# A change to a kernel

A Trainium2 kernel in raw Bass. Each change is traced through the code before it is run; then its result is given, and at the end why.

## The inputs

The reference program's inputs, by name, type and shape:

~~~text
x: float32 [12500, 32]
src: int32 [200000]
dst: int32 [200000]
edge_attr_10: float32 [200000, 10]
edge_attr_3: float32 [200000, 3]
edge_weight: float32 [200000]
L0_gnn_attn_w: float32 [64]
L1_gnn_w: float32 [4, 32, 32]
L1_gnn_fc_w: float32 [1, 64]
L1_gnn_fc_b: float32 [1]
L1_gnn_bias: float32 [32]
L2_gnn_W1: float32 [10, 16]
L2_gnn_W2: float32 [16, 896]
L3_gnn_W1: float32 [64, 32]
L3_gnn_b1: float32 [32]
L3_gnn_gamma1: float32 [32]
L3_gnn_beta1: float32 [32]
L3_gnn_W2: float32 [32, 32]
L3_gnn_b2: float32 [32]
L3_gnn_gamma2: float32 [32]
L3_gnn_beta2: float32 [32]
~~~

## The kernel

This version passes the check below. Parts that the changes do not touch are left out, as marked.

~~~python
import math
from contextlib import ExitStack
import concourse.bass as bass
from concourse import mybir
ALU = mybir.AluOpType
ACT = mybir.ActivationFunctionType
AX = mybir.AxisListType
F32 = mybir.dt.float32
BF16 = mybir.dt.bfloat16
I32 = mybir.dt.int32
P = 128
N, E, D = 12500, 200000, 32
EC = 1568
# ... lines 14 to 19 left out
SG = 28
STAGES = EC // SG
RT = 16
NEG = -3.0e38
# ... lines 24 to 29 left out
class Phase:
# ... lines 31 to 37 left out
    def ps(self, name, shape, dt=F32):
        return self.stack.enter_context(self.nc.psum_tensor(f"{self.name}_{name}", shape, dt))
    def sem(self, name):
        s = self.nc.alloc_semaphore(f"{self.name}_{name}")
        self.sems.append(s)
        return s
# ... lines 44 to 48 left out
class Steps:
    def __init__(self, eng, sem):
        self.eng, self.sem, self.n, self.base = eng, sem, 0, 0
    def did(self, ins):
        ins.then_inc(self.sem, 1)
# ... lines 54 to 56 left out
    def step(self, ins):
        self.did(ins)
# ... lines 59 to 124 left out
def load_keys(nc, K):
    with phase(nc, "keys") as ph:
# ... lines 127 to 134 left out
        pt = [ph.ps(f"pt{i}", [112, 2, P]) for i in range(2)]
        s_in, s_own, s_tr, s_ev, s_out, s_m = (ph.sem(x) for x in ("in", "own", "tr", "ev", "out", "m"))
        with nc.Block() as block:
# ... lines 138 to 149 left out
            def _(v):
# ... lines 151 to 167 left out
                for b in range(14):
                    v.wait_ge(s_tr, b + 1)
# ... lines 170 to 172 left out
            def _(pe):
                pe.wait_ge(s_own, 11)
                for b in range(14):
# ... lines 176 to 178 left out
                    pe.transpose(pt[b % 2][:, 1, :], hi_f[:, 112 * b:112 * b + 112], K.ident[:]).then_inc(s_tr, 1)
def one_hots(v, K, out_lo, out_hi, lo, hi, col):
    v_lo = lo[:, bass.ds(col, RT)].unsqueeze(2).to_broadcast([P, RT, P])
    v_hi = hi[:, bass.ds(col, RT)].unsqueeze(2).to_broadcast([P, RT, HI])
    lane = K.lane_b[:].unsqueeze(1).to_broadcast([P, RT, P])
# ... lines 184 to 186 left out
class Histogram:
    def __init__(self, nc, K, ph, name, lo, hi, start_out, end_out, start_sb):
        self.nc, self.K, self.ph, self.name, self.lo, self.hi, self.start_out, self.end_out, self.start_sb = nc, K, ph, name, lo, hi, start_out, end_out, start_sb
        self.oh_lo = [ph.sb(f"{name}_oh_lo{k}", [P, RT, P], BF16) for k in range(2)]
        self.oh_hi = [ph.sb(f"{name}_oh_hi{k}", [P, RT, HI], BF16) for k in range(2)]
        self.cnt = ph.ps(f"{name}_cnt", [HI, P])
        self.off = ph.ps(f"{name}_off", [HI, 1])
# ... lines 194 to 200 left out
        self.s_zero, self.s_cnt, self.s_own, self.s_tot, self.s_off, self.s_done, self.s_out = (
            ph.sem(f"{name}_{x}") for x in ("zero", "cnt", "own", "tot", "off", "done", "out"))
    def vector(self, v):
        S = self
# ... lines 205 to 224 left out
        S = self
# ... lines 226 to 238 left out
        S = self
# ... lines 240 to 243 left out
class Ranks:
    def __init__(self, nc, K, ph, hist):
        self.nc, self.K, self.ph, self.hist = nc, K, ph, hist
# ... lines 247 to 251 left out
        self.before = ph.sb("rk_before", [P, 2 * RT])
        self.own = ph.sb("rk_own", [P, 2 * RT])
        self.run_sb = [ph.sb(f"rk_run_sb{k}", [HI, P]) for k in range(2)]
        self.run = ph.ps("rk_run", [HI, P])
        self.look = [ph.ps(f"rk_look{k}", [P, P]) for k in range(2)]
        names = ("oh", "used", "rows", "rows_used")
        self.s_oh, self.s_used, self.s_rows, self.s_rows_used = ([ph.sem(f"rk_{x}{k}") for k in range(2)] for x in names)
        self.s_run, self.s_copied, self.s_look, self.s_read, self.s_own, self.s_junk = (
            ph.sem(f"rk_{x}") for x in ("run", "copied", "look", "read", "own", "junk"))
    def vector(self, v):
        S, K = self, self.K
# ... lines 263 to 267 left out
        with v.Fori(0, EC // RT // 2) as i:
            st.loop(i, 2)
            for k in range(2):
# ... lines 271 to 277 left out
                for j in range(RT):
                    c = k * RT + j
                    v.wait_ge(S.s_junk, i * (2 * RT) + c + 1)
                    v.scalar_tensor_tensor(out=S.junk[j % 2][:], in0=S.krow[k][:, j * P:(j + 1) * P],
                                           scalar=K.src_f[:, bass.ds(col + j, 1)], in1=K.tri[:],
                                           op0=ALU.is_equal, op1=ALU.mult,
                                           accum_out=S.own[:, c:c + 1]).then_inc(S.s_junk, 1)
                    v.wait_ge(S.s_look, i * (2 * RT) + c + 1)
                    v.tensor_tensor_reduce(out=S.junk[2 + j % 2][:], in0=S.look[j % 2][:], in1=S.oh_lo[k][:, j, :],
                                           scale=1.0, scalar=0.0, op0=ALU.mult, op1=ALU.add,
# ... lines 288 to 290 left out
                st.step(v.tensor_tensor(K.pos[:, bass.ds(col, RT)], S.before[:, k * RT:k * RT + RT],
                                        S.own[:, k * RT:k * RT + RT], ALU.add))
# ... lines 293 to 295 left out
        S, K = self, self.K
# ... lines 297 to 315 left out
        self.nc, self.K, self.ph, self.table, self.width, self.idx = nc, K, ph, table, width, idx
# ... lines 317 to 319 left out
        self.s_ix, self.s_rows, self.s_out, self.s_free = ([ph.sem(f"g_{x}{k}") for k in range(2)] for x in names)
    def gpsimd(self, g):
        S = self
# ... lines 323 to 332 left out
def store_gathered(G, sp, out, attn):
# ... lines 334 to 337 left out
    def turn(i, last):
        for k in range(2):
# ... lines 340 to 343 left out
            sp.dma_start(attn[:, bass.ds(t * SG, SG)].unsqueeze(2), G.st[k][:, :, w - 1:w],
# ... lines 345 to 353 left out
def sort_and_gather(nc, K):
    with phase(nc, "sort") as ph:
# ... lines 356 to 361 left out
        s_z, s_zero = ph.sem("z"), ph.sem("zeroed")
        with nc.Block() as block:
# ... lines 364 to 370 left out
            def _(v):
                v.memset(zero[:], 0.0).then_inc(s_z, 1)
# ... lines 373 to 381 left out
            def _(act):
                act.wait_ge(s_z, 1)
# ... lines 384 to 397 left out
    S = rk
# ... lines 399 to 417 left out
def layernorm(v, act, ph, K, sems):
    s_own, s_var, s_std = sems
# ... lines 420 to 423 left out
    def wide(a):
        return a[:].unsqueeze(2).to_broadcast([P, NC_, D])
# ... lines 426 to 437 left out
    def scalar(act):
        act.wait_ge(s_var, 1)
        act.activation(std[:], var[:], ACT.Sqrt, bias=eps[:, 0:1], scale=1.0 / D).then_inc(s_std, 1)
    return vector, scalar
def table0(nc, K):
    with phase(nc, "t0") as ph:
# ... lines 444 to 446 left out
        s_w, s_tab, s_out = ph.sem("w"), ph.sem("tab"), ph.sem("out")
        sems = ph.sem("own"), ph.sem("var"), ph.sem("std")
        vec, sca = layernorm(None, None, ph, K, sems)
        with nc.Block() as block:
# ... lines 451 to 457 left out
            def _(v):
# ... lines 459 to 463 left out
                for s, out in ((0, tab[:, :, D]), (1, K.b0[:])):
                    w = aw[:, s * D:(s + 1) * D].unsqueeze(1).to_broadcast([P, NC_, D])
# ... lines 466 to 481 left out
def places(nc, K, O, start, end):
    with phase(nc, f"pl_{O.name}") as ph:
        a, b, t, spare = (ph.sb(x, [P, NC_]) for x in "abts")
        spare_i = ph.sb("spare_i", [P, NC_], I32)
        s_in, s_own, s_io = ph.sem("in"), ph.sem("own"), ph.sem("io")
# ... lines 487 to 507 left out
def carries(nc, K, O):
    with phase(nc, f"ca_{O.name}") as ph:
# ... lines 510 to 512 left out
        pt = ph.ps("pt", [P, P])
        s_own, s_wide, s_t = ph.sem("own"), ph.sem("wide"), ph.sem("t")
        with nc.Block() as block:
            @block.vector
            def _(v):
# ... lines 518 to 528 left out
                v.tensor_copy(wide[:], lead[:, EC - 1:EC].to_broadcast([P, P])).then_inc(s_wide, 1)
# ... lines 530 to 537 left out
def mend_and_read(nc, K, name, O, rows, W, ends, op, out):
    pieces = [(a, min(a + 64, W)) for a in range(0, W, 64)]
    with phase(nc, name) as ph:
        full = [ph.sb(f"full{a}", [b - a, P + 1]) for a, b in pieces]
        carry, row = ph.sb("carry", [P, W]), ph.sb("row", [P, W])
        pt = ph.ps("pt", [64, P])
        pc = ph.ps("pc", [P, W])
        s_t, s_own, s_full, s_c, s_row, s_mended, s_back, s_out = (
            ph.sem(x) for x in ("t", "own", "full", "c", "row", "mended", "back", "out"))
        with nc.Block() as block:
# ... lines 548 to 558 left out
            def _(v):
                st = Steps(v, s_own)
                for n, (a, b) in enumerate(pieces):
                    st.step(v.memset(full[n][:, 0:1], 0.0))
                    v.wait_ge(s_t, n + 1)
                    if op == ALU.add:
                        ins = v.tensor_tensor_scan(full[n][:, 1:P + 1], O.span[0:b - a, :], pt[0:b - a, :], 0.0, ALU.mult, ALU.add)
                    else:
                        ins = v.tensor_tensor_scan(full[n][:, 1:P + 1], O.span_neg[0:b - a, :], pt[0:b - a, :], NEG, ALU.add, ALU.max)
                    ins.then_inc(s_full, 1)
# ... lines 569 to 599 left out
def max_scan(nc, K, name, O, vals, rows, W, ends):
    with phase(nc, name) as ph:
        neg = ph.sb("neg", [P, EC])
        m = ph.sb("m", [P, EC, W])
        s_own, s_m, s_out = ph.sem("own"), ph.sem("m"), ph.sem("out")
# ... lines 605 to 619 left out
def bound(nc, K, name, b, top, out, W, slope):
    with phase(nc, name) as ph:
        t = ph.sb("t", [P, NC_, W])
        s_own = ph.sem("own")
# ... lines 624 to 631 left out
def exponentials(nc, K, name, O, vals, fill, init, W, slope, ex):
    HC = EC // 2
    with phase(nc, name) as ph:
# ... lines 635 to 637 left out
        s_in, s_own, s_e, s_ex, s_f = (ph.sem(x) for x in ("in", "own", "e", "ex", "f"))
# ... lines 639 to 676 left out
def weighted_sums(nc, K, name, O, rows, Win, ex, W, out, CH):
    WO = W * (D + 1)
    with phase(nc, name) as ph:
        inp = [ph.sb(f"in{k}", [P, CH, Win]) for k in range(2)]
        acc = [ph.sb(f"acc{k}", [P, CH, WO]) for k in range(2)]
        s_in, s_used, s_acc, s_out, s_free = ([ph.sem(f"{x}{k}") for k in range(2)] for x in ("in", "used", "acc", "out", "free"))
        s_own = ph.sem("own")
        pairs = EC // CH // 2
        with nc.Block() as block:
# ... lines 686 to 693 left out
            def _(v):
# ... lines 695 to 698 left out
                with v.Fori(0, pairs) as i:
                    st.loop(i, 4 * W + 2 * WO)
                    for k in range(2):
# ... lines 702 to 704 left out
                        for h in range(W):
                            x = ex[:, h, bass.ds(col, CH)]
                            st.did(v.tensor_tensor(acc[k][:, :, h * D:(h + 1) * D], inp[k][:, :, 0:D],
                                                   x.unsqueeze(2).to_broadcast([P, CH, D]), ALU.mult))
# ... lines 709 to 729 left out
def permute(nc, K, name, O, fill, init, W, WO, out):
    with phase(nc, name) as ph:
# ... lines 732 to 735 left out
        s_own = ph.sem("own")
# ... lines 737 to 767 left out
                        v.sem_inc(s_buf[k], 1)
                    st.end_loop(pairs)
            @block.gpsimd
            def _(g):
                with g.Fori(0, pairs) as i:
                    for k in range(2):
                        g.wait_ge(s_buf[k], i + 1)
                        g.wait_ge(s_in[k], 32 * i + 32)
                        g.nop(nofuse=True)
                        for j in range(SG):
                            g.indirect_dma_start(out, bass.IndirectOffsetOnAxis(ap=ix[k][:, j:j + 1], axis=0),
                                                 buf[k][:, j, :], None).then_inc(s_put[k], 16)
            @block.scalar
            def _(act):
                for k in range(2):
                    act.sem_inc(s_free[k], 1)
                with act.Fori(0, pairs) as i:
                    for k in range(2):
                        act.wait_ge(s_put[k], (16 * SG) * i + 16 * SG)
                        act.sem_inc(s_free[k], 1)
def store_pos(nc, K):
    with phase(nc, "pos") as ph:
        t = ph.sb("t", [P, EC], I32)
        s_t, s_out = ph.sem("t"), ph.sem("out")
        with nc.Block() as block:
            @block.vector
            def _(v):
                v.tensor_copy(t[:], K.pos[:]).then_inc(s_t, 1)
            @block.sync
            def _(sp):
                sp.wait_ge(s_t, 1)
                sp.dma_start(K.pos_i.rearrange("(p c) -> p c", p=P), t[:]).then_inc(s_out, 16)
                sp.wait_ge(s_out, 16)
def unpack(nc, K, rows, W, vals):
    CH = 196
    with phase(nc, "unpack") as ph:
        inp = [ph.sb(f"in{k}", [P, CH, W]) for k in range(2)]
        key = ph.sb("key", [P, EC])
        prev = ph.sb("prev", [P, 1])
        s_in, s_a, s_v = ([ph.sem(f"{x}{k}") for k in range(2)] for x in ("in", "a", "v"))
        s_own, s_prev, s_key = ph.sem("own"), ph.sem("prev"), ph.sem("key")
        pairs = EC // CH // 2
        with nc.Block() as block:
            @block.sync
            def _(sp):
                with sp.Fori(0, pairs) as i:
                    for k in range(2):
                        sp.wait_ge(s_a[k], i + 1)
                        sp.wait_ge(s_v[k], i + 1)
                        sp.dma_start(inp[k][:].rearrange("p c w -> p (c w)"),
                                     rows.rearrange("(p c) w -> p (c w)", p=P)[:, bass.ds((i * 2 + k) * (CH * W), CH * W)]).then_inc(s_in[k], 16)
                sp.wait_ge(s_key, 1)
                sp.dma_start(prev[1:P, :], key[0:P - 1, EC - 1:EC]).then_inc(s_prev, 16)
            @block.scalar
            def _(act):
                for k in range(2):
                    act.sem_inc(s_a[k], 1)
                with act.Fori(0, pairs) as i:
                    for k in range(2):
                        col = (i * 2 + k) * CH
                        act.wait_ge(s_in[k], 16 * i + 16)
                        for h in range(HEADS):
                            last = act.copy(vals[:, h, bass.ds(col, CH)], inp[k][:, :, D + h])
                        last.then_inc(s_a[k], 1)
            @block.vector
            def _(v):
                st = Steps(v, s_own)
                for k in range(2):
                    v.sem_inc(s_v[k], 1)
                st.step(v.memset(prev[:], -1.0))
                with v.Fori(0, pairs) as i:
                    for k in range(2):
                        v.wait_ge(s_in[k], 16 * i + 16)
                        v.tensor_copy(key[:, bass.ds((i * 2 + k) * CH, CH)], inp[k][:, :, W - 1]).then_inc(s_v[k], 1)
                v.wait_ge(s_v[1], pairs + 1)
                v.wait_ge(s_v[0], pairs + 1)
                v.sem_inc(s_key, 1)
                st.did(v.tensor_copy(K.o_s.first_i[:], key[:, 0:1]))
                st.did(v.tensor_tensor(K.keep_s[:, 1:EC], key[:, 1:EC], key[:, 0:EC - 1], ALU.is_equal))
                v.wait_ge(s_prev, 16)
                st.did(v.tensor_tensor(K.keep_s[:, 0:1], key[:, 0:1], prev[:], ALU.is_equal))
                st.settle()
MUL, MOUT, KH = 16, 8, 16
FW = 96
NOUT = 48
TANH_GAIN = 1.593
INV_SQRT3 = 0.5773502691896258
PW_S, PW_V = 0.17677669529663687, 0.25
def edge_weights(nc, K, wall):
    c0 = math.sqrt(2.0) / math.sqrt(10.0) / 4.0
    r32 = math.sqrt(1.5)
    with phase(nc, "wall") as ph:
        a = ph.sb("a", [32, 3, KH, MOUT])
        b = ph.sb("b", [48, 2, KH, MOUT])
        ao = ph.sb("ao", [32, 3, MOUT, KH])
        bo = ph.sb("bo", [48, MOUT, KH])
        cc = ph.sb("cc", [32, 1])
        s_z, s_in, s_own, s_done, s_out = (ph.sem(x) for x in ("z", "in", "own", "done", "out"))
        W2 = K.in_W2.rearrange("k (i u w) -> i u k w", i=7, u=MUL)
        with nc.Block() as block:
            @block.sync
            def _(sp):
                for r, parts in enumerate(((0, 2, 4), (1, 3, 6))):
                    for n, i in enumerate(parts):
                        sp.dma_start(a[16 * r:16 * r + 16, n, :, :], W2[i]).then_inc(s_in, 16)
                for r in range(3):
                    for n, i in enumerate((5, 6)):
                        sp.dma_start(b[16 * r:16 * r + 16, n, :, :], W2[i]).then_inc(s_in, 16)
                sp.wait_ge(s_z, 1)
                sp.wait_ge(s_done, 1)
                out = wall[:, 0:NOUT * KH].rearrange("p (o k) -> p o k", k=KH)
                sp.dma_start(out[0:32, 0:24, :], ao[:].rearrange("p n w k -> p (n w) k")).then_inc(s_out, 16)
                v = out[:, 24:48, :].rearrange("p (w i) k -> p w i k", i=3)
                for i in range(3):
                    sp.dma_start(v[32 + 16 * i:48 + 16 * i, :, i, :], bo[16 * i:16 * i + 16, :, :]).then_inc(s_out, 16)
                sp.dma_start(wall[80:90, NOUT * KH:], K.in_W1).then_inc(s_out, 16)
                sp.wait_ge(s_out, 80)
            @block.vector
            def _(v):
                st = Steps(v, s_own)
                v.memset(wall[:], 0.0).then_inc(s_z, 1)
                st.step(v.memset(cc[:], r32 * PW_V * c0))
                st.step(v.memset(cc[0:16, :], PW_V * c0))
                v.wait_ge(s_in, 16 * 12)
                st.did(v.tensor_scalar(ao[:, 0:2, :, :], a[:, 0:2, :, :].rearrange("p n k w -> p n w k"), PW_S * c0, None, ALU.mult))
                st.did(v.tensor_scalar(ao[:, 2, :, :], a[:, 2, :, :].rearrange("p k w -> p w k"), cc[:, 0:1], None, ALU.mult))
                st.did(v.tensor_scalar(b[:, 0, :, :], b[:, 0, :, :], INV_SQRT3 * PW_V * c0, None, ALU.mult))
                st.step(v.tensor_scalar(b[:, 1, :, :], b[:, 1, :, :], r32 / 3 * PW_V * c0, None, ALU.mult))
                st.step(v.tensor_tensor(bo[:], b[:, 0, :, :].rearrange("p k w -> p w k"), b[:, 1, :, :].rearrange("p k w -> p w k"), ALU.subtract))
                v.sem_inc(s_done, 1)
def unit_vectors(nc, K, n, gain):
    with phase(nc, "unit") as ph:
        sq = ph.sb("sq", [P, EC, 3])
        ln, zero = ph.sb("ln", [P, EC]), ph.sb("zero", [P, 1])
        s_in, s_own, s_a, s_b = (ph.sem(x) for x in ("in", "own", "a", "b"))
        with nc.Block() as block:
            @block.sync
            def _(sp):
                sp.dma_start(n.rearrange("p c w -> p (c w)"), K.vec.rearrange("(p c) -> p c", p=P)).then_inc(s_in, 16)
                sp.dma_start(gain, K.nrm.rearrange("(p c) -> p c", p=P)).then_inc(s_in, 16)
            @block.vector
            def _(v):
                st = Steps(v, s_own)
                st.did(v.memset(zero[:], 0.0))
                v.wait_ge(s_in, 32)
                st.step(v.tensor_tensor(sq[:], n, n, ALU.mult))
                st.step(v.tensor_reduce(ln[:], sq[:], AX.X, ALU.add))
                v.sem_inc(s_a, 1)
                st.did(v.tensor_scalar(gain, gain, TANH_GAIN, None, ALU.mult))
                v.wait_ge(s_b, 1)
                st.step(v.reciprocal(ln[:], ln[:]))
                st.step(v.tensor_tensor(n, n, ln[:].unsqueeze(2).to_broadcast([P, EC, 3]), ALU.mult))
            @block.scalar
            def _(act):
                act.wait_ge(s_a, 1)
                act.activation(ln[:], ln[:], ACT.Sqrt, bias=zero[:, 0:1]).then_inc(s_b, 1)
def edge_network(nc, K, O, table, fill, init, wall, n, gain, out):
    with phase(nc, "net") as ph:
        G = Gather(nc, K, ph, table, D, K.src)
        hd = [ph.sb(f"hd{k}", [P, SG, D]) for k in range(2)]
        F = [ph.sb(f"F{k}", [P, SG, FW]) for k in range(2)]
        t3 = ph.sb("t3", [P, SG, 16, 3])
        fT = [ph.sb(f"fT{k}", [FW, P]) for k in range(2)]
        hk = [ph.sb(f"hk{k}", [P, KH]) for k in range(2)]
        pr = [ph.sb(f"pr{k}", [P, 2, NOUT, KH]) for k in range(2)]
        o = ph.sb("o", [P, SG, NOUT])
        u3 = ph.sb("u3", [P, SG, MOUT, 3])
        res = [ph.sb(f"res{k}", [P, SG, D]) for k in range(2)]
        last = ph.sb("last", [P, D])
        pf = [ph.ps(f"pf{k}", [FW, P]) for k in range(2)]
# ... lines 938 to 947 stand in the diff
                turn(i, 1, True)
            turn(pairs - 1, 0, True)
            turn(pairs - 1, 1, False)
        def following(i, k):
            return (i, 1) if k == 0 else (i + 1, 0)
        with nc.Block() as block:
            @block.gpsimd
            def _(g):
                G.gpsimd(g)
            @block.sync
            def _(sp):
                def load(i, k):
                    t = i * 2 + k
                    sp.wait_ge(s_cp[k], i + 1)
                    sp.dma_start(hd[k][:].rearrange("p c w -> p (c w)"),
                                 fill[0:EP, :].rearrange("(p c) w -> p (c w)", p=P)[:, bass.ds(t * (SG * D), SG * D)]).then_inc(s_in[k], 16)
                    G.load_index(sp, k, t)
                    sp.sem_inc(G.s_free[k], 1)
                    sp.wait_ge(s_Fu[k], i + 1)
                    sp.dma_start(F[k][:, :, 80:90], K.emb.rearrange("(p c w) -> p c w", p=P, w=10)[:, bass.ds(t * SG, SG), :]).then_inc(s_emb[k], 16)
                def store(i, k):
                    sp.wait_ge(s_res[k], i + 1)
                    sp.dma_start(out[0:EP, :].rearrange("(p c) w -> p (c w)", p=P)[:, bass.ds((i * 2 + k) * (SG * D), SG * D)],
                                 res[k][:].rearrange("p c w -> p (c w)")).then_inc(s_out[k], 16)
                    sp.wait_ge(s_out[k], 16 * i + 16)
                    sp.sem_inc(s_free[k], 1)
                sp.wait_ge(s_z, 1)
                for k in range(2):
                    load(0, k)
                with sp.Fori(0, pairs - 1) as i:
                    for k in range(2):
                        load(i + 1, k)
                        store(i, k)
                for k in range(2):
                    store(pairs - 1, k)
            @block.vector
            def _(v):
                st = Steps(v, s_own)
                for k in range(2):
                    st.did(v.memset(F[k][:], 0.0))
                st.step(v.tensor_copy(last[:], init))
                v.sem_inc(s_z, 1)
                st.step(v.memset(res[1][:, SG - 1, :], 0.0))
                def hold(i, k):
                    col = (i * 2 + k) * SG
                    v.wait_ge(s_in[k], 16 * i + 16)
                    for c in range(D):
                        st.did(v.tensor_tensor_scan(hd[k][:, :, c], O.keep[:, bass.ds(col, SG)], hd[k][:, :, c],
                                                    last[:, c:c + 1], ALU.mult, ALU.add))
                    st.settle()
                    st.step(v.tensor_copy(last[:], hd[k][:, SG - 1, :]))
                    v.sem_inc(s_xs[k], 1)
                def dots(i, k):
                    col = (i * 2 + k) * SG
                    v.wait_ge(s_cp[k], i + 2)
                    nn = n[:, bass.ds(col, SG), :].unsqueeze(2).to_broadcast([P, SG, 16, 3])
                    st.step(v.tensor_tensor(t3[:], F[k][:, :, 32:80].rearrange("p c (i u) -> p c u i", i=3), nn, ALU.mult))
                    st.step(v.tensor_reduce(F[k][:, :, 16:32], t3[:], AX.X, ALU.add))
                    v.sem_inc(s_F[k], 1)
                def columns(i, k):
                    for j in range(0, SG + 2, 2):
                        b = (j // 2) % 2
                        if j < SG:
                            q2 = i * SG + k * (SG // 2) + j // 2
                            v.wait_ge(s_red, q2 + 1)
# ... lines 1013 to 1023 stand in the diff
                def outputs(i, k):
                    t = i * 2 + k
                    col = t * SG
                    nn = n[:, bass.ds(col, SG), :].unsqueeze(2).to_broadcast([P, SG, MOUT, 3])
                    cw = o[:, :, 16:24].unsqueeze(3).to_broadcast([P, SG, MOUT, 3])
                    vv = o[:, :, 24:48].rearrange("p c (w i) -> p c w i", i=3)
                    st.step(v.tensor_tensor(u3[:], cw, nn, ALU.mult))
                    st.step(v.tensor_tensor(vv, vv, u3[:], ALU.add))
                    gg = gain[:, bass.ds(col, SG)].unsqueeze(2)
                    v.wait_ge(s_tanh, t + 1)
                    v.wait_ge(s_free[k], i + 1)
                    gt = o[:, :, 8:16].unsqueeze(3).to_broadcast([P, SG, MOUT, 3])
                    st.did(v.tensor_tensor(res[k][:, :, 0:8], o[:, :, 0:8], gg.to_broadcast([P, SG, 8]), ALU.mult))
                    st.step(v.tensor_tensor(o[:, :, 8:16], o[:, :, 8:16], gg.to_broadcast([P, SG, 8]), ALU.mult))
                    st.step(v.tensor_tensor(res[k][:, :, 8:32].rearrange("p c (w i) -> p c w i", i=3), vv, gt, ALU.mult))
                    for c in range(D):
                        st.did(v.tensor_tensor_scan(res[k][:, :, c], O.keep[:, bass.ds(col, SG)], res[k][:, :, c],
                                                    res[1 - k][:, SG - 1, c:c + 1], ALU.mult, ALU.add))
                    st.settle()
                    v.sem_inc(s_res[k], 1)
                def turn(i, k, more):
                    if more:
                        hold(*following(i, k))
                    columns(i, k)
                    if more:
                        dots(*following(i, k))
                    outputs(i, k)
                hold(0, 0)
                dots(0, 0)
                with v.Fori(0, pairs - 1) as i:
                    st.loop(i, 2 * (D + 1 + 2 + 5 + D))
                    turn(i, 0, True)
                    turn(i, 1, True)
                st.end_loop(pairs - 1)
                turn(pairs - 1, 0, True)
                turn(pairs - 1, 1, False)
                st.step(v.tensor_copy(K.ends[:, 0:D], res[1][:, SG - 1, :]))
            @block.tensor
            def _(pe):
# ... lines 1063 to 1068 stand in the diff
                        pe.wait_ge(s_emb[k], 16 * i + 16)
                        for j in range(SG + 1):
                            b = (j - 1) % 2
                            if j < SG:
                                q = i * per + k * SG + j
                                pe.wait_ge(s_fT, q + 1)
                                pe.transpose(pf[j % 2][:], F[k][:, j, :], K.ident[:]).then_inc(s_tr, 1)
                            if j >= 1:
# ... lines 1077 to 1082 stand in the diff
            @block.scalar
            def _(act):
                act.sem_inc(s_fT, 2)
                act.sem_inc(s_red, 2)
                for k in range(2):
                    act.sem_inc(s_free[k], 1)
                    act.sem_inc(s_cp[k], 1)
                def place(i, k, part):
                    e, c = part // 4, part % 4
                    x = (G.st[k], hd[k])[e]
                    if part == 0:
                        act.wait_ge(G.s_rows[k], (16 * SG) * i + 16 * SG)
                        act.wait_ge(s_emb[k], 16 * i + 16)
                    if part == 4:
                        act.wait_ge(s_xs[k], i + 1)
                    if c == 0:
                        act.copy(F[k][:, :, 8 * e:8 * e + 8], x[:, :, 0:8])
                    else:
                        ins = act.copy(F[k][:, :, 16 + 16 * c + 8 * e:24 + 16 * c + 8 * e],
                                       x[:, :, 8:32].rearrange("p c (u i) -> p c u i", i=3)[:, :, :, c - 1])
                        if part == 7:
                            ins.then_inc(s_cp[k], 1)
                def turn(i, k, more):
                    t = i * 2 + k
                    for j in range(SG + 1):
                        if j < SG:
                            q = i * per + k * SG + j
                            act.wait_ge(s_tr, q + 1)
                            act.copy(fT[j % 2][:], pf[j % 2][:]).then_inc(s_fT, 1)
                        if j >= 1:
# ... lines 1113 to 1118 stand in the diff
                    act.activation(o[:, :, 0:16], o[:, :, 0:16], ACT.Tanh).then_inc(s_tanh, 1)
                for part in range(8):
                    place(0, 0, part)
                turns(act, turn)
BN_EPS = 1e-5
CB = 112
def first_sums(nc, K, O, fill, init, rows, out, stats):
    CH = CB
    with phase(nc, "z") as ph:
        a = [ph.sb(f"a{k}", [P, CH, D]) for k in range(2)]
        b = [ph.sb(f"b{k}", [P, CH, D]) for k in range(2)]
        sq = ph.sb("sq", [P, CH, D])
        last = ph.sb("last", [P, D])
        one = ph.sb("one", [P, 1])
        zz = ph.sb("zz", [P, 448])
        p1, p2 = ph.ps("p1", [1, 448]), ph.ps("p2", [1, 448])
        s_in, s_z, s_out, s_free = ([ph.sem(f"{x}{k}") for k in range(2)] for x in ("in", "z", "out", "free"))
        s_own, s_sq, s_pe, s_one, s_fin = (ph.sem(x) for x in ("own", "sq", "pe", "one", "fin"))
        pairs = EC // CH // 2
        with nc.Block() as block:
            @block.sync
            def _(sp):
                with sp.Fori(0, pairs) as i:
                    for k in range(2):
                        t = i * 2 + k
                        sp.wait_ge(s_free[k], i + 1)
                        for x, src in ((a, fill[0:EP, :]), (b, rows)):
                            sp.dma_start(x[k][:].rearrange("p c w -> p (c w)"),
                                         src.rearrange("(p c) w -> p (c w)", p=P)[:, bass.ds(t * (CH * D), CH * D)]).then_inc(s_in[k], 16)
            @block.vector
            def _(v):
                st = Steps(v, s_own)
                st.did(v.memset(one[:], 1.0))
                st.did(v.memset(zz[:], 0.0))
                st.step(v.tensor_copy(last[:], init))
                v.sem_inc(s_one, 1)
                with v.Fori(0, pairs) as i:
                    st.loop(i, 2 * (D + 2))
                    for k in range(2):
                        col = (i * 2 + k) * CH
                        v.wait_ge(s_in[k], 32 * i + 32)
                        for c in range(D):
                            st.did(v.tensor_tensor_scan(a[k][:, :, c], O.keep[:, bass.ds(col, CH)], a[k][:, :, c],
                                                        last[:, c:c + 1], ALU.mult, ALU.add))
                        st.settle()
                        st.did(v.tensor_copy(last[:], a[k][:, CH - 1, :]))
                        st.step(v.tensor_tensor(b[k][:], a[k][:], b[k][:], ALU.add))
                        v.sem_inc(s_z[k], 1)
                    st.end_loop(pairs)
                v.wait_ge(s_fin, 1)
                st.did(v.tensor_copy(stats[:, 0, :], p1[:]))
                st.did(v.tensor_copy(stats[:, 1, :], p2[:]))
                st.settle()
            @block.scalar
            def _(act):
                for k in range(2):
                    act.sem_inc(s_free[k], 1)
                act.sem_inc(s_pe, 1)
                with act.Fori(0, pairs) as i:
                    for k in range(2):
                        t = i * 2 + k
                        act.wait_ge(s_z[k], i + 1)
                        act.dma_start(out.rearrange("(p c) w -> p (c w)", p=P)[:, bass.ds(t * (CH * D), CH * D)],
                                      b[k][:].rearrange("p c w -> p (c w)")).then_inc(s_out[k], 16)
                        act.wait_ge(s_pe, t + 1)
                        act.activation(sq[:], b[k][:], ACT.Square).then_inc(s_sq, 1)
                        act.wait_ge(s_pe, t + 2)
                        act.wait_ge(s_out[k], 16 * i + 16)
                        act.sem_inc(s_free[k], 1)
            @block.tensor
            def _(pe):
                pe.wait_ge(s_one, 1)
                pe.matmul(p1[:], one[:], zz[:], start=True, stop=False, skip_group_check=True)
                pe.matmul(p2[:], one[:], zz[:], start=True, stop=False, skip_group_check=True)
                with pe.Fori(0, pairs) as i:
                    for k in range(2):
                        t = i * 2 + k
                        pe.wait_ge(s_z[k], i + 1)
                        bf, sf = b[k][:].rearrange("p c w -> p (c w)"), sq[:].rearrange("p c w -> p (c w)")
                        for m in range(CH * D // 448):
# ... lines 1199 to 1205 left out
def bn_coefficients(v, st, s_a, s_b, total, total_sq, pad, gamma, beta, scale, shift, t, eps):
# ... lines 1207 to 1217 left out
    st.step(v.tensor_tensor(scale, t, gamma, ALU.mult))
    st.step(v.tensor_tensor(t, total, scale, ALU.mult))
    st.step(v.tensor_tensor(shift, beta, t, ALU.subtract))
def norm1(nc, K, stats, z, coef):
    with phase(nc, "bn1") as ph:
# ... lines 1223 to 1225 left out
        pt = ph.ps("pt", [P, 2])
        s_in, s_own, s_a, s_b, s_row, s_t = (ph.sem(x) for x in ("in", "own", "a", "b", "row", "t"))
        with nc.Block() as block:
            @block.sync
            def _(sp):
                for n, x in enumerate((K.in_g1, K.in_be1)):
                    sp.dma_start(r[:, n, :], x.unsqueeze(0)).then_inc(s_in, 16)
                sp.dma_start(r[:, 2, :], z[EP - 1:EP, :]).then_inc(s_in, 16)
            @block.vector
            def _(v):
# ... lines 1236 to 1241 left out
                for n in range(2):
                    st.step(v.tensor_copy(row[:, n, :, :], r[:, 5 + n, :].unsqueeze(1).to_broadcast([1, 4, D])))
# ... lines 1244 to 1256 left out
def second_product(nc, K, z, coef, out, sums):
    G7, NCH = CB // 16, EC // CB
    with phase(nc, "y") as ph:
# ... lines 1260 to 1266 left out
        pt = [ph.ps(f"pt{k}", [P, 512]) for k in range(2)]
        py = [ph.ps(f"py{k}", [P, 512]) for k in range(2)]
        s_in, s_used, s_y, s_out, s_free = ([ph.sem(f"{x}{k}") for k in range(2)] for x in ("in", "used", "y", "out", "free"))
        s_z, s_w, s_t, s_r, s_p, s_e, s_q, s_own, s_sum = (ph.sem(x) for x in ("z", "w", "t", "r", "p", "e", "q", "own", "sum"))
        pairs = NCH // 2
        with nc.Block() as block:
            @block.sync
            def _(sp):
                sp.wait_ge(s_z, 1)
                for c in range(4):
                    sp.dma_start(m2[c * D:(c + 1) * D, c * D:(c + 1) * D], K.in_M2).then_inc(s_w, 16)
                    sp.dma_start(b2[c * D:(c + 1) * D, :], K.in_b2.unsqueeze(1)).then_inc(s_w, 16)
# ... lines 1279 to 1309 left out
            def _(act):
                act.sem_inc(s_r, 2)
                with act.Fori(0, pairs) as i:
                    for k in range(2):
                        for g in range(G7):
# ... lines 1315 to 1317 left out
                            act.activation(rT[b][:], pt[b][:], ACT.Relu, bias=coef[:, 1:2], scale=coef[:, 0:1]).then_inc(s_r, 1)
# ... lines 1319 to 1325 left out
            def _(v):
                st = Steps(v, s_own)
                v.memset(m2[:], 0.0).then_inc(s_z, 1)
# ... lines 1329 to 1358 left out
def norm2(nc, K, sums, yT, coef):
    NCH, G7 = EC // CB, CB // 16
    with phase(nc, "bn2") as ph:
# ... lines 1362 to 1365 left out
        ps = ph.ps("ps", [P, 2])
        s_in, s_own, s_a, s_b, s_g, s_t = (ph.sem(x) for x in ("in", "own", "a", "b", "g", "t"))
        with nc.Block() as block:
            @block.sync
            def _(sp):
                for q in range(4):
                    sp.dma_start(c[q * D:(q + 1) * D, 0:1], K.in_g2.unsqueeze(1)).then_inc(s_in, 16)
                    sp.dma_start(c[q * D:(q + 1) * D, 1:2], K.in_be2.unsqueeze(1)).then_inc(s_in, 16)
# ... lines 1374 to 1376 left out
            def _(v):
# ... lines 1378 to 1387 left out
                st.step(v.tensor_copy(col[:], ps[:]))
# ... lines 1389 to 1391 left out
            def _(pe):
                pe.wait_ge(s_g, 1)
                pe.matmul(ps[:], gath[:], row[:], start=True, stop=True).then_inc(s_t, 1)
# ... lines 1395 to 1398 left out
def last_sums(nc, K, O, yT, coef, out):
    G7, NCH = CB // 16, EC // CB
    with phase(nc, "r") as ph:
        yi = [ph.sb(f"yi{k}", [P, 28 * P]) for k in range(2)]
        acc = [ph.sb(f"acc{k}", [P, CB, D]) for k in range(2)]
        pt = [ph.ps(f"pt{k}", [P, 512]) for k in range(2)]
        s_in, s_used, s_r, s_acc, s_out, s_free = ([ph.sem(f"{x}{k}") for k in range(2)] for x in ("in", "used", "r", "acc", "out", "free"))
        s_t, s_c, s_own = ph.sem("t"), ph.sem("c"), ph.sem("own")
        pairs = NCH // 2
        with nc.Block() as block:
# ... lines 1409 to 1415 left out
            def _(act):
                with act.Fori(0, pairs) as i:
                    for k in range(2):
                        act.wait_ge(s_in[k], 16 * i + 16)
                        act.activation(yi[k][:], yi[k][:], ACT.Relu, bias=coef[:, 1:2], scale=coef[:, 0:1]).then_inc(s_r[k], 1)
# ... lines 1421 to 1469 left out
def safe_reciprocal(v, st, O, den, out, W):
    has = O.has[:].unsqueeze(2).to_broadcast([P, NC_, W])
# ... lines 1472 to 1476 left out
class BlockProduct:
    def __init__(self, ph, K, wide, M, out_fn):
        self.ph, self.K, self.wide, self.M, self.out_fn = ph, K, wide, M, out_fn
        self.pt = [ph.ps(f"bp_pt{k}", [P, P]) for k in range(2)]
        self.po = [ph.ps(f"bp_po{k}", [P, 4 * M]) for k in range(2)]
# ... lines 1482 to 1484 left out
        S = self
# ... lines 1486 to 1497 left out
        S = self
# ... lines 1499 to 1504 left out
        S = self
# ... lines 1506 to 1510 left out
def node1(nc, K, R):
    with phase(nc, "n1") as ph:
# ... lines 1513 to 1518 left out
        s_w, s_h, s_wide = ph.sem("w"), ph.sem("h"), ph.sem("wide")
        sems = ph.sem("own"), ph.sem("var"), ph.sem("std")
        vec, sca = layernorm(None, None, ph, K, sems)
        def out_fn(v, b, n, po):
            v.tensor_scalar(K.b1[:, 4 * b:4 * b + n, :], po[:, :, 0:HEADS], fb[:, 0:1], None, ALU.add).then_inc(s_h, 1)
            return v.tensor_copy(K.t1[:, 4 * b:4 * b + n, D:D + HEADS], po[:, :, HEADS:8])
        bp = BlockProduct(ph, K, wide, 8, out_fn)
        with nc.Block() as block:
# ... lines 1527 to 1533 left out
            def _(v):
# ... lines 1535 to 1537 left out
                for s in range(2):
                    f = fw[:, s * D:(s + 1) * D].unsqueeze(1).to_broadcast([P, HEADS, D])
# ... lines 1540 to 1544 left out
                st.step(v.tensor_tensor(R[:, :, 0:D], R[:, :, 0:D], rec[:].to_broadcast([P, NC_, D]), ALU.mult))
# ... lines 1546 to 1551 left out
                v.wait_ge(s_h, NB)
# ... lines 1553 to 1561 left out
def node2(nc, K, R):
    with phase(nc, "n2") as ph:
# ... lines 1564 to 1568 left out
        pt = [ph.ps(f"pt{k}", [P, 4, P]) for k in range(2)]
        po = [ph.ps(f"po{k}", [P, 4, D]) for k in range(2)]
        s_w, s_r, s_t, s_c, s_o, s_x = (ph.sem(x) for x in ("w", "r", "t", "c", "o", "x"))
        sems = ph.sem("own"), ph.sem("var"), ph.sem("std")
        vec, sca = layernorm(None, None, ph, K, sems)
        with nc.Block() as block:
# ... lines 1575 to 1579 left out
            def _(v):
# ... lines 1581 to 1583 left out
                for h in range(HEADS):
                    st.did(v.tensor_tensor(R[:, :, h * D:(h + 1) * D], R[:, :, h * D:(h + 1) * D],
                                           rec[:, :, h:h + 1].to_broadcast([P, NC_, D]), ALU.mult))
                v.wait_ge(s_w, 32)
                X = K.X[:].rearrange("p (c d) -> p c d", d=D)
                st.did(v.tensor_tensor(X, X, bias[:].unsqueeze(1).to_broadcast([P, NC_, D]), ALU.add))
# ... lines 1590 to 1624 left out
def add_sums(v, st, K, O, R):
    X = K.X[:].rearrange("p (c d) -> p c d", d=D)
    st.step(v.tensor_tensor(R, R, O.has[:].unsqueeze(2).to_broadcast([P, NC_, D]), ALU.mult))
    st.step(v.tensor_tensor(X, X, R, ALU.add))
def node3(nc, K, R):
    with phase(nc, "n3") as ph:
        b1 = ph.sb("b1", [P, D])
        wide = ph.sb("wide", [P, 4 * 2 * D])
        s_w, s_h, s_wide, s_z = ph.sem("w"), ph.sem("h"), ph.sem("wide"), ph.sem("z")
        sems = ph.sem("own"), ph.sem("var"), ph.sem("std")
        vec, sca = layernorm(None, None, ph, K, sems)
        def out_fn(v, b, n, po):
            v.tensor_copy(K.tA[:, 4 * b:4 * b + n, :], po[:, :, 0:D]).then_inc(s_h, 1)
            return v.tensor_tensor(K.tB[:, 4 * b:4 * b + n, :], po[:, :, D:2 * D],
                                   b1[:].unsqueeze(1).to_broadcast([P, n, D]), ALU.add)
        bp = BlockProduct(ph, K, wide, 2 * D, out_fn)
        with nc.Block() as block:
            @block.sync
            def _(sp):
                sp.wait_ge(s_z, 1)
# ... lines 1645 to 1650 left out
            def _(v):
                st = Steps(v, sems[0])
                v.memset(wide[:], 0.0).then_inc(s_z, 1)
# ... lines 1654 to 1658 left out
                v.wait_ge(s_h, NB)
# ... lines 1660 to 1668 left out
def finish(nc, K, R):
    with phase(nc, "fin") as ph:
        s_own, s_x, s_out = ph.sem("own"), ph.sem("x"), ph.sem("out")
# ... lines 1672 to 1687 left out
def program(nc, args, out, stop=99):
    K = Kit()
    (K.in_x, K.in_src, K.in_dst, K.in_emb, K.in_vec, K.in_nrm, K.in_aw, K.in_w, K.in_fw, K.in_fb, K.in_bias,
     K.in_W1, K.in_W2, K.in_M1, K.in_b1, K.in_g1, K.in_be1, K.in_M2, K.in_b2, K.in_g2, K.in_be2) = args
    K.out = out
    def dram(name, shape, dt=F32):
        return nc.dram_tensor(name, shape, dt).ap()
    K.src, K.dst = dram("src_pad", (EP,), I32), dram("dst_pad", (EP,), I32)
    K.emb, K.vec, K.nrm = dram("emb_pad", (EP * 10,)), dram("vec_pad", (EP * 3,)), dram("nrm_pad", (EP,))
    K.key_rows, K.hi_rows = dram("key_rows", (EP,)), dram("hi_rows", (EP,), BF16)
    K.start_s, K.end_s, K.start_d, K.end_d = (dram(x, (NN,)) for x in ("start_s", "end_s", "start_d", "end_d"))
    K.table0 = dram("table0_rows", (NN, 33))
    K.rows0 = dram("rows0", (EP * 33,))
    K.zeroed = []
    with ExitStack() as res:
        def sb(name, shape, dt=F32):
            return res.enter_context(nc.sbuf_tensor(name, shape, dt))
        K.ident, K.tri, K.lane = sb("ident", [P, P]), sb("tri", [P, P]), sb("lane", [P, P])
        K.lane_b, K.lane_i = sb("lane_b", [P, P], BF16), sb("lane_i", [P, P], I32)
        K.pcol, K.pcol_i = sb("pcol", [P, 1]), sb("pcol_i", [P, 1], I32)
        K.X, K.H = sb("X", [P, NC_ * D]), sb("H", [P, 4 * NB, D])
        K.b0 = sb("b0", [P, NC_])
        K.b1 = sb("b1", [P, NC_, HEADS])
        K.keep_d, K.keep_s = sb("keep_d", [P, EC]), sb("keep_s", [P, EC])
        K.src_f = sb("src_f", [P, EC])
        K.ends = sb("ends", [P, 33 * HEADS])
        K.init = sb("init", [P, 36])
        K.o_d, K.o_s = Order(sb, "od", K.keep_d), Order(sb, "os", K.keep_s)
# ... lines 1716 to 1723 left out
        K.pos_i = dram("pos_i", (EP,), I32)
# ... lines 1725 to 1727 left out
        K.zeroed = [flat(a) for a in (fill_d2, fill_d36, fill_d32, fill_s8, fill_s32)]
        K.zeroed += [flat(a[EP:EP + P, :]) for a in (rowsM1, rowsM4, rowsS1, rowsS4, rowsS2, rowsS3)]
        with ExitStack() as lay:
# ... lines 1731 to 1747 left out
            a0 = K.a0[:].unsqueeze(1)
            max_scan(nc, K, "mx0", K.o_d, a0, rowsM1, 1, K.ends[:, 0:1])
            mend_and_read(nc, K, "mr0", K.o_d, rowsM1, 1, K.ends[:, 0:1], ALU.max, top[:])
            bound(nc, K, "bd0", K.b0[:].unsqueeze(2), top[:], f2[:], 1, 0.01)
# ... lines 1752 to 1783 left out
        with ExitStack() as lay:
# ... lines 1785 to 1787 left out
            wall, nv, gain = lsb("wall", [FW, NOUT * KH + KH]), lsb("nv", [P, EC, 3]), lsb("gain", [P, EC])
            edge_weights(nc, K, wall)
            unit_vectors(nc, K, nv[:], gain[:])
            edge_network(nc, K, K.o_d, tab32, fill_d32, K.init[:, 0:D], wall, nv[:], gain[:], rowsS2)
# ... lines 1792 to 1834 left out
~~~

## The check

Each version is built for the chip and then run in the instruction-level simulator with its race detector on. The run must end, and the outputs must be finite and agree with the reference within bounds. A version can fail by a data race, a semaphore race, a deadlock, NaN or inf, wrong values, a read of memory that it has not written, or a refusal by the build. The simulator fills memory that was never written with NaN and refuses most reads of bytes that still belong to an earlier tile. The race detector takes semaphore waits and drains, with what follows from them, as order. Queue order serves between TensorE's matmuls and transposes, except in the row-tile case below; on another engine it does not order a compute instruction's write after an earlier compute instruction's read, whatever the distance. It also counts as data races, when nothing orders them, two engines on one PSUM bank and 32-partition quadrant, reads included; two matmuls from different row tiles of one tiling mode into one bank and quadrant; and two Pool instructions in which different Q7 cores both read or both write the same 16 partitions, the cores being counted from each operand's start partition. A wait on an engine's compute instruction covers its earlier compute instructions. Most reads of SBUF or PSUM bytes last written under another tensor's name are refused, padding included.

## Change 1, to the kernel above

~~~diff
--- before.py
+++ after.py
@@ -938,10 +938,11 @@
         pp = [ph.ps(f"pp{k}", [P, 1024]) for k in range(2)]
         names = ("in", "xs", "cp", "emb", "F", "Fused", "res", "out", "free")
         s_in, s_xs, s_cp, s_emb, s_F, s_Fu, s_res, s_out, s_free = ([ph.sem(f"{x}{k}") for k in range(2)] for x in names)
-        (s_own, s_tr, s_fT, s_P, s_h, s_pr, s_red, s_tanh_in, s_tanh, s_z) = (
-            ph.sem(x) for x in ("own", "tr", "fT", "P", "h", "pr", "red", "tanh_in", "tanh", "z"))
+        (s_own, s_tr, s_fT, s_P, s_h, s_pr, s_pa, s_red, s_tanh_in, s_tanh, s_z) = (
+            ph.sem(x) for x in ("own", "tr", "fT", "P", "h", "pr", "pa", "red", "tanh_in", "tanh", "z"))
         pairs = STAGES // 2
         per = 2 * SG
+        KD = 10
         def turns(eng, turn):
             with eng.Fori(0, pairs - 1) as i:
                 turn(i, 0, True)
@@ -1013,11 +1014,12 @@
                             for c in range(2):
                                 q = i * per + k * SG + j + c
                                 v.wait_ge(s_h, q + 1)
-                                v.tensor_tensor(pr[b][:, c, :, :], pp[c][:, 0:NOUT * KH].rearrange("p (o k) -> p o k", k=KH),
-                                                hk[c][:].unsqueeze(1).to_broadcast([P, NOUT, KH]), ALU.mult).then_inc(s_pr, 1)
+                                v.tensor_tensor(pr[b][:, c, :, 0:KD], pp[c][:, 0:NOUT * KH].rearrange("p (o k) -> p o k", k=KH)[:, :, 0:KD],
+                                                hk[c][:, 0:KD].unsqueeze(1).to_broadcast([P, NOUT, KD]), ALU.mult).then_inc(s_pr, 1)
                         if j >= 2:
                             q = i * per + k * SG + j - 2
                             v.wait_ge(s_pr, q + 4)
+                            v.wait_ge(s_pa, q + 4)
                             v.tensor_reduce(o[:, j - 2:j, :], pr[1 - b][:], AX.X, ALU.add).then_inc(s_red, 1)
                     v.wait_ge(s_red, i * SG + (k + 1) * (SG // 2) + 2)
                     v.sem_inc(s_tanh_in, 1)
@@ -1063,6 +1065,7 @@
                 pe.sem_inc(s_Fu[0], 1)
                 pe.sem_inc(s_Fu[1], 1)
                 pe.sem_inc(s_pr, 2)
+                pe.sem_inc(s_pa, 2)
                 with pe.Fori(0, pairs) as i:
                     for k in range(2):
                         pe.wait_ge(s_F[k], i + 1)
@@ -1077,6 +1080,7 @@
                                 q = i * per + k * SG + j - 1
                                 pe.wait_ge(s_fT, q + 3)
                                 pe.wait_ge(s_pr, q + 1)
+                                pe.wait_ge(s_pa, q + 1)
                                 pe.matmul(pp[b][:, 512:NOUT * KH + KH], fT[b][:], wall[:, 512:], start=True, stop=True)
                                 pe.matmul(pp[b][:, 0:512], fT[b][:], wall[:, 0:512], start=True, stop=True).then_inc(s_P, 1)
                         pe.sem_inc(s_Fu[k], 1)
@@ -1113,6 +1117,13 @@
                             q = i * per + k * SG + j - 1
                             act.wait_ge(s_P, q + 1)
                             act.activation(hk[(j - 1) % 2][:], pp[(j - 1) % 2][:, NOUT * KH:NOUT * KH + KH], ACT.Relu).then_inc(s_h, 1)
+                            c, b = (j - 1) % 2, ((j - 1) // 2) % 2
+                            act.wait_ge(s_h, q + 1)
+                            act.wait_ge(s_red, i * SG + k * (SG // 2) + (j - 1) // 2 + 1)
+                            for u in range(KD, KH):
+                                ins = act.activation(pr[b][:, c, :, u], pp[c][:, 0:NOUT * KH].rearrange("p (o k) -> p o k", k=KH)[:, :, u],
+                                                     ACT.Copy, scale=hk[c][:, u:u + 1])
+                            ins.then_inc(s_pa, 1)
                         if more and 16 <= j < 24:
                             place(*following(i, k), j - 16)
                     act.wait_ge(s_tanh_in, t + 1)
~~~

### Trace

1. Diff hunks in order.
 - Semaphore list: adds `s_pa` (semaphore "pa"). A constant `KD = 10` is added; no buffer or bank is resized.
 - Vector `columns`: the product now covers k = 0..9 of each 16. It writes `pr[b][:, c, :, 0:10]` and reads `pp[c][:, 0:768]` with the last dim cut to 10, and `hk[c][:, 0:10]`. The reduce gains `v.wait_ge(s_pa, q + 4)`.
 - Tensor prologue: `pe.sem_inc(s_pa, 2)`.
 - Tensor matmul: gains `pe.wait_ge(s_pa, q + 1)` before writing `pp[b]`.
 - Scalar `turn`: after the Relu come waits on `s_h` and `s_red`, then six `activation(... ACT.Copy, scale=hk[c][:, u:u + 1])` for u = 10..15. They read `pp[c]` and write `pr[b][:, c, :, u]`; the last increments `s_pa`.

2. Shapes and banks. `pp[k]` is `[P, 1024]` fp32, 4096 bytes per partition, so two 2 KiB banks each. `NOUT * KH` = 768, so columns 0..511 lie in the first bank and 512..767 in the second, with the hidden part at 768..783 also in the second. Vector reads o*16 + 0..9 for o = 0..47: o = 0..31 in the first bank, o = 32..47 in the second. Scalar reads o*16 + u for the same o, so it touches both banks too. All 128 partitions means all four quadrants. The column split separates addresses, not banks.

3. Legality of new operands. Each Copy reads `[P, 48]` fp32 from PSUM with step 16 and writes `[P, 48]` fp32 to SBUF with step 16. ScalarE may read PSUM and write SBUF, and a `[P, 1]` scale from SBUF is a normal ACTIVATE operand. The Trainium skill page on activation tables says only that id 128 gets Copy operand handling; whether the builder takes a pointer scale with Copy is not settled by a printed line. No printed line refuses it.

4. Does scalar read `hk[c]` before its Relu has landed? Relu for q ends with `.then_inc(s_h, 1)`; printed lines show no other increment of `s_h`. For q = 0 the wait is `s_h >= 1`, for q = 27 it is 28. The line `act.wait_ge(s_h, q + 1)` closes the same-engine read-after-write.

5. Does scalar overwrite `pr[b]` before the old reduce has read it? `act.sem_inc(s_red, 2)` seeds 2. Stage 0: q = 0, 1 (pair 0, b = 0) wait `s_red >= 1`; q = 2, 3 (pair 1) wait 2; q = 4 (pair 2, b = 0) waits 3, which is the seed plus the reduce of pair 0. At q = 27, pair 13 waits 14 = 2 + 12 reduces, so pair 11 (b = 1) has been reduced. Stage k = 1 pair 0 (global pair 14, b = 0) waits 15 = 2 + 13, so pair 12 is reduced. Buffer reuse is covered.

6. Does the reduce see all of `pr`? `s_pa` is 2 from tensor, then one per q. At j = 2, q = 0 the wait is 4, meaning scalar's q = 0 and 1 are done. At j = 28, q = 26 it is 30, meaning through q = 27. All 16 k values are therefore written: 0..9 by vector, 10..15 by scalar.

7. Could the seed make `s_pa` ambiguous? Scalar's first increment follows `act.wait_ge(s_P, q + 1)`, which needs a tensor matmul issued after the prologue `pe.sem_inc(s_pa, 2)`. The seed precedes every scalar increment through that chain, so value 4 can only be seed plus q = 0, 1.

8. Deadlock? Scalar at q = 4 waits `s_red` = 3. The reduce of pair 0 comes after vector's products for q = 2, 3, which need `s_h >= 4`; Relu for q = 3 was already issued and does not depend on that reduce. It also needs `s_pa >= 4`, met after scalar q = 1. Tensor at q = 2 needs `s_pr >= 3` and `s_pa >= 3`, the q = 0 product and copies. In a middle stage, say i = 5, k = 0, pair 0 waits 141 = 2 + 139 reduces, while 140 belong to finished stages. Vector's `hold` stands before `columns`, with loads whose `s_cp` and `s_Fu` conditions come from the previous stages. For the last stage the count pattern is unchanged. No cycle appears.

9. Does tensor overwrite `pp` while scalar reads it? Matmul q reuses the buffer of q - 2. `pe.wait_ge(s_pa, q + 1)` means the seed plus q - 1 scalar increments, covering q - 2. For q = 2 that is 3, so scalar's q = 0 copies have finished. That side is guarded against both readers.

10. Are the two readers of `pp[c]` ordered against each other? Take q = 0, c = 0. Relu reads `pp[0]` and raises `s_h` to 1. Vector holds at `v.wait_ge(s_h, q + 1)`, is released at 1 and reads `pp[0]` in both banks. Scalar holds at `act.wait_ge(s_h, q + 1)`, released by the same 1, and at `act.wait_ge(s_red, ... + 1)` = 1, met by its own seed. It then reads the same two banks six times. Scalar has no wait on `s_pr`. Vector's only wait on `s_pa` stands before the reduce, after its products.

11. Could `s_red` order them indirectly later on? At q = 4 scalar waits 3, the reduce of pair 0, which is after vector's products for q = 2, 3 but before its q = 4 product. So it covers older products only. Vector's product for q = 4 waits `s_red >= 3` and `s_h >= 5`, neither of which follows scalar's q = 4 copies. Middle and last q have the same form: nothing in either direction, on every iteration.

12. Does it matter that both only read? The Trainium skill on PSUM states that ScalarE-read with VectorE-read on one bank × quadrant raises `PSUM_COLLISION`, even at disjoint columns, and the check counts reads as well. The old code had only Relu on scalar's side, and vector waited for it through `s_h`, so that pair was ordered. The new copies lie after that increment and are not.

13. Weighing. Counts, buffer reuse and values are in order; the `pr` writes hit distinct bytes. A builder objection to Copy with a pointer scale is possible but unsupported by printed lines. The certain fault is the unordered vector and scalar reads of `pp[c]`, first at q = 0 in `edge_network`. The forecast is a data race of the PSUM bank kind.

Verdict before the run: it fails with a data race (chance of passing: 3 in 100).

### Result

The version failed with a data race.

~~~text
PsumBankConflict: PSUM bank conflict (core 0): DVE READ(net_pp0) and the earlier Activation READ(net_pp0) both use PSUM bank 2, partitions 0-31, and nothing orders them: the earlier instruction is Activation instruction #1946 and engine DVE is only synchronized with Activation instructions through #1940.
Prior Instruction I-9333 : ACT Activation out=[dt.float32@net_pr0_set+15:[[1536, 128], [16, 48]]] in=[dt.float32@net_pp0_set+15:[[1024, 128], [16, 48]], 0, dt.float32@net_hk0_set+15:[[16, 128], [1, 1]], 0] func=ActivationFunctionType.Copy  update:S[net_pa]++1
Current Instruction I-7773 : DVE TensorTensor wait:S[net_h]>=R[DVE_tmp_7770] out=[dt.float32@net_pr0_set:[[1536, 128], [16, 48], [1, 10]]] in=[dt.float32@net_pp0_set:[[1024, 128], [16, 48], [1, 10]], dt.float32@net_hk0_set:[[16, 128], [0, 48], [1, 10]]] op=AluOpType.mult  update:S[net_pr]++1
~~~

## Trying a fix

Step 10 found it: the Activation read of net_pp0 at offset 15, #1946, is the u = 15 Copy, and DVE's product, released by net_h, is synchronized only through #1940, the Relu six instructions earlier. Scalar must wait for product q before copying.

~~~diff
--- before.py
+++ after.py
@@ -1121,4 +1121,5 @@
                             act.wait_ge(s_h, q + 1)
                             act.wait_ge(s_red, i * SG + k * (SG // 2) + (j - 1) // 2 + 1)
+                            act.wait_ge(s_pr, q + 3)
                             for u in range(KD, KH):
                                 ins = act.activation(pr[b][:, c, :, u], pp[c][:, 0:NOUT * KH].rearrange("p (o k) -> p o k", k=KH)[:, :, u],
~~~

The seed 2 plus products 0 to q make q + 3, so the copies follow product q; the next product on that bank needs Relu q + 2, queued behind them. Product q needs only Relu q and older reduces, whose s_pa counts stop before q, so no cycle appears. Later s_pr increments follow the counted ones. The remaining risk is a fault in values or in left-out lines that the race hid, which seems small. Chance of passing: 92 in 100.

The patched version passed the check.

The run confirms that scalar's wait for product q orders the two reads; the patched version was not run on a chip. It cures the fault. Given up: copies q follow product q, and product q + 1 follows Relu q + 1, queued behind them, so products and copies alternate. A vector wait on `s_pa` before the product is another place, which was not tried. "Product q needs only Relu q and older reduces" omits `hold`, which waits on `s_in`, and the earlier `dots` and `outputs`, which wait on `s_cp`, `s_tanh` and `s_free`; the run ended without a deadlock.

## Why change 1 failed

The rule comes from the message and from the Trainium skill on PSUM: ScalarE and VectorE reads of one bank × quadrant that overlap in time raise `PSUM_COLLISION` and mostly return wrong data. Before the change, `s_h` put the Relu before the product, and `s_pr`, the matmul and `s_P` put the product before the next Relu on those banks. A chip would be harmed whenever the reads overlap.

The trace in hindsight. The forecast was right. Step 10 decided it, with step 11 ruling out `s_red` as an indirect order and step 12 giving the rule for two reads. The recounted waits and seeds in steps 5 to 9 hold. Step 3 is wrong where it says that the tables page "says only that id 128 gets Copy operand handling": that page also says that bias and scale as immediates or per-partition SBUF pointers work the same whichever table is read. The first run settles step 3's doubt, since its message prints the Copy with a pointer scale, and the patched version passed with it. The message names a buffer of even q. Step 8's finding of no cycle also passes through the left-out bodies of `Gather` and `Steps`, which the change does not touch; the patched version ran to its end.

To carry over. When part of a PSUM read moves from VectorE to ScalarE, compare banks and quadrants rather than columns, and look for a wait that orders the two engines' reads, since a shared release by one semaphore orders neither after the other.
